# A change to a kernel

A Trainium2 kernel in raw Bass. Each change is traced through the code before it is run; then its result is given, and at the end why.

## The inputs

From the reference program:

~~~python
kernel_name = 'mk_flamingo_gated_d1_seqx_r4_1e1a6c'
~~~

The reference program's inputs, by name, type and shape:

~~~text
x: float32 [8, 256, 512]
ctx_2048: float32 [8, 256, 512]
g_xattn: float32 [1]
g_ffn: float32 [1]
L0_xattn_theta_w: float32 [128, 256]
L0_xattn_theta_b: float32 [128]
L0_xattn_phi_w: float32 [128, 256]
L0_xattn_phi_b: float32 [128]
L0_xattn_g_w: float32 [128, 256]
L0_xattn_g_b: float32 [128]
L0_xattn_ln_gamma: float32 [128, 512]
L0_xattn_ln_beta: float32 [128, 512]
L0_xattn_out_w: float32 [256, 128]
L0_xattn_out_b: float32 [256]
L0_ffn_w1: float32 [2048, 512]
L0_ffn_w2: float32 [2048, 512]
L0_ffn_w3: float32 [512, 2048]
~~~

## The kernel

This version passes the check below.

~~~python
from contextlib import ExitStack
import concourse.bass as bass
from concourse import mybir
F32 = mybir.dt.float32
BF16 = mybir.dt.bfloat16
F32R = mybir.dt.float32r
ALU = mybir.AluOpType
ACT = mybir.ActivationFunctionType
AX_X = mybir.AxisListType.X
P = 128
ROUND = 1.5 * 2.0 ** 23
LN_EPS = 1e-5
RMS_EPS = 1e-6
QUANT_EPS = 1e-5
QMAX = 127.0
class Tally:
    def __init__(self, sem):
        self.sem, self.n = sem, 0
    def inc(self, ins):
        ins.then_inc(self.sem, 1)
        self.n += 1
    def wait(self, eng):
        eng.wait_ge(self.sem, self.n)
def gated_cross_attention_bitffn(nc, x, ctx_in, gates_in, biases_in, theta_wt, phi_wt, g_wt, gamma, beta, out_wt, w1t, w2t, w3t,
                                 out):
    B, D, T = x.shape
    L = theta_wt.shape[1]
    FF = w1t.shape[1]
    DH = D // P
    TC = T // P
    NT = B * DH
    NU = NT // 2
    KI = T // P
    KF = FF // P
    FC = FF // 512
    WCOLS = KI * FF
    WCH = WCOLS // 4
    WP = WCOLS // 8
    HF = FF // 2
    assert L == P and D == 2 * P and T == 512 and B == 8 and FC == 4 and KF * T == WCOLS
    x_v = x.rearrange("b (h p) t -> b p h t", p=P)
    c_v = ctx_in.rearrange("b (h p) t -> b p h t", p=P)
    out_v = out.rearrange("b (h p) t -> p (b h) t", p=P)
    w_views = [w1t.rearrange("(k p) f -> p k f", p=P), w2t.rearrange("(k p) f -> p k f", p=P),
               w3t.rearrange("(k p) o -> p k o", p=P)]
    with ExitStack() as ctx:
        def sb(name, shape, dt=F32):
            return ctx.enter_context(nc.sbuf_tensor(name, shape, dt))
        def ps(name, shape, dt=F32):
            return ctx.enter_context(nc.psum_tensor(name, shape, dt))
        def sem(name):
            return ctx.enter_context(nc.semaphore(name))
        stage = sb("stage", [P, 2 * WCOLS])
        wq = sb("wq", [P, 3 * WCOLS], BF16)
        x2 = sb("x2", [P, NT * T])
        c_sb = sb("c_sb", [P, 2, DH, T])
        xn = sb("xn", [P, DH, T])
        th = sb("th", [P, 2, T], F32R)
        ph = sb("ph", [P, 2, T], F32R)
        gs = sb("gs", [P, 2, T])
        prob = sb("prob", [P, 2, TC, T])
        probT = sb("probT", [P, 2, T])
        hn = sb("hn", [P, T])
        theta_w = sb("theta_w", [P, DH, L])
        phi_w = sb("phi_w", [P, DH, L])
        g_w = sb("g_w", [P, DH, L])
        out_w = sb("out_w", [P, D])
        gam = sb("gam", [P, T])
        bet = sb("bet", [P, T])
        biases = sb("biases", [P, 3 + DH])
        gates = sb("gates", [P, 2])
        tg = sb("tg", [P, 2])
        ident = sb("ident", [P, P])
        identb = sb("identb", [P, P], BF16)
        avg = sb("avg", [P, P])
        neground = sb("neground", [P, 1])
        neghalf = sb("neghalf", [P, 2])
        xst = sb("xst", [P, DH, 6])
        xmv = sb("xmv", [P, DH, 2])
        xve = sb("xve", [P, DH])
        xrs = sb("xrs", [P, DH])
        nmax = sb("nmax", [P, TC])
        esum = sb("esum", [P, TC])
        rsum = sb("rsum", [P, TC])
        tst = sb("tst", [P, 6])
        tmv = sb("tmv", [P, 2])
        tsc = sb("tsc", [P, 8])
        wsum = sb("wsum", [P, 3, 8])
        wpart = sb("wpart", [P, 1])
        wmt = sb("wmt", [P, 1])
        winv = sb("winv", [P, 1])
        fk = sb("fk", [P, 3])
        y_odd = sb("y_odd", [P, 2, T])
        fst_u = sb("fst", [P, 2, 2, 6])
        fmv_u = sb("fmv", [P, 2, 2, 2])
        fsc_u = sb("fsc", [P, 2, 12, 2])
        s12 = sb("s12", [P, 2, 2, 2])
        m2 = sb("m2", [P, 2])
        ssq = sb("ssq", [P, 2])
        hsc = sb("hsc", [P, 8])
        dq = sb("dq", [P, 4])
        S1 = WCOLS
        y_sb = [stage[:, S1:S1 + WP].rearrange("p (k t) -> p k t", k=2), y_odd]
        xq = stage[:, S1 + WP:S1 + WP + T].bitcast(BF16)
        xT = [stage[:, S1 + WP + (1 + k) * T:S1 + WP + (2 + k) * T].bitcast(BF16) for k in range(2)]
        sil = [stage[:, S1 + WP + (3 + k) * T:S1 + WP + (4 + k) * T] for k in range(3)]
        h_sb = [stage[:, S1 + (4 + 2 * k) * WP:S1 + (6 + 2 * k) * WP] for k in range(2)]
        hq = [prob[:, k, 0:2].rearrange("p a t -> p (a t)").bitcast(BF16) for k in range(2)]
        hT = [prob[:, k, 2:4].rearrange("p a t -> p (a t)").bitcast(BF16) for k in range(2)]
        xo = [stage[:, 4 * WP + k * T:4 * WP + (k + 1) * T] for k in range(2)]
        junk = xn[:, :, :].rearrange("p h t -> p (h t)")
        banks = [ps(f"bank{n}", [P, 512]) for n in range(8)]
        b_th, b_ph, b_g, b_tx, b_at, b_st = banks[0], banks[1], banks[2], banks[3], banks[6], banks[7]
        b_pt = [banks[4], banks[5]]
        def b_sc(i, c):
            return banks[(4, 5, 6, 2)[c] if i == 0 else (0, 1, 0, 2)[c]]
        b_dn = [banks[3], banks[7]]
        pair0, pair1, pair2 = (banks[0], banks[1]), (banks[2], banks[6]), (banks[4], banks[5])
        def up_banks(n):
            if n < 8:
                return (pair0, pair1, pair0, pair2, pair0, pair2, pair0, pair2)[n]
            return (pair1, pair0, pair2)[(n - 8) % 3]
        (consts_loaded, theta_w_loaded, phi_w_loaded, g_w_loaded, small_loaded, ident_made, gates_ready, xvar_ready, xrstd_ready, xn_ready, cb_made,
         xc_made, proj_done, th_ready, ph_ready, g_ready, thl_ready, phl_ready, sc_done, smax_ready, exp_done, rsum_ready,
         pnorm_ready, pT_done, pT_ready, tx_done, lmean_ready, mu_done, dev_ready, var_done, txvar_ready, txrstd_ready,
         gam_done, hn_ready, z_ready, out_done, x2_ready, wabs_done, wpart_ready, wtot_done, winv_ready, wround_done,
         wq_done) = [sem(n) for n in (
            "consts_loaded", "theta_w_loaded", "phi_w_loaded", "g_w_loaded", "small_loaded", "ident_made", "gates_ready", "xvar_ready",
            "xrstd_ready", "xn_ready", "cb_made", "xc_made", "proj_done", "th_ready", "ph_ready", "g_ready", "thl_ready",
            "phl_ready", "sc_done", "smax_ready", "exp_done", "rsum_ready", "pnorm_ready", "pT_done", "pT_ready", "tx_done",
            "lmean_ready", "mu_done", "dev_ready", "var_done", "txvar_ready", "txrstd_ready", "gam_done", "hn_ready",
            "z_ready", "out_done", "x2_ready", "wabs_done", "wpart_ready", "wtot_done", "winv_ready", "wround_done",
            "wq_done")]
        x_loaded = [sem(f"x_loaded{b}") for b in range(B)]
        c_loaded = [sem(f"c_loaded{s}") for s in range(2)]
        w_loaded = [[sem(f"w_loaded{k}{c}") for c in range(4)] for k in range(2)]
        (fvar_ready, y_ready, fr_ready, fqs_ready, xq_ready, s12_ready, up1_done, up2_done,
         sil_done, hm_done, sq_done, hms_ready, hr_ready, qs_ready, hq_ready, dn_done, xo_ready, tail_a_ready, tail_q_ready,
         tail_t_done, tail_T_ready) = [sem(n) for n in (
            "fvar_ready", "y_ready", "fr_ready", "fqs_ready", "xq_ready", "s12_ready",
            "up1_done", "up2_done", "sil_done", "hm_done", "sq_done", "hms_ready", "hr_ready", "qs_ready", "hq_ready",
            "dn_done", "xo_ready", "tail_a_ready", "tail_q_ready", "tail_t_done", "tail_T_ready")]
        tail_q1_ready, tail_T1_ready = sem("tail_q1_ready"), sem("tail_T1_ready")
        xT_loaded = [sem(f"xT_loaded{k}") for k in range(2)]
        hT_loaded = [[sem(f"hT_loaded{k}{h}") for h in range(2)] for k in range(2)]
        xo_free = [sem(f"xo_free{k}") for k in range(2)]
        dve_chain, pool_chain = sem("dve_chain"), sem("pool_chain")
        NSMALL, NCONST = 2, 3
        block = ctx.enter_context(nc.Block())
        def piece(k, p):
            at = (k % 2) * WCOLS + p * WP
            return stage[:, at:at + WP]
        @block.sync
        def _(sp):
            def load_x(b):
                sp.dma_start(x2[:, 2 * b * T:2 * (b + 1) * T].rearrange("p (h t) -> p h t", h=DH), x_v[b])\
                    .then_inc(x_loaded[b], 16)
            def load_c(b):
                if b >= 2:
                    sp.wait_ge(xc_made, 2 * (b - 1))
                sp.dma_start(c_sb[:, b % 2], c_v[b]).then_inc(c_loaded[b % 2], 16)
            def load_weight(k, c):
                n = w_views[k].shape[1] // 4
                if k == 2:
                    sp.wait_ge(wq_done, 2 * c + 2)
                dst = stage[:, (k % 2) * WCOLS + c * WCH:(k % 2) * WCOLS + (c + 1) * WCH]
                sp.dma_start(dst.rearrange("p (k f) -> p k f", k=n), w_views[k][:, n * c:n * (c + 1), :])\
                    .then_inc(w_loaded[k % 2][c], 16)
            load_x(0)
            load_c(0)
            load_x(1)
            load_c(1)
            for c in range(4):
                load_weight(0, c)
            for dst, src in ((gam[:, :], gamma), (bet[:, :], beta), (out_w[:, :], out_wt)):
                sp.dma_start(dst, src).then_inc(consts_loaded, 16)
            load_x(2)
            load_weight(1, 0)
            load_weight(1, 1)
            load_c(2)
            load_weight(1, 2)
            load_weight(1, 3)
            load_x(3)
            load_c(3)
            load_x(4)
            load_x(5)
            load_c(4)
            load_x(6)
            load_x(7)
            load_weight(2, 0)
            load_c(5)
            load_weight(2, 1)
            load_weight(2, 2)
            load_c(6)
            load_weight(2, 3)
            load_c(7)
            def turn_x(u):
                sp.wait_ge(xq_ready, u + 1)
                if u >= 2:
                    sp.wait_ge(up2_done, 8 * (u - 1))
                sp.dma_start_transpose(xT[u % 2].rearrange("p (n r) -> p n r", r=P), xq).then_inc(xT_loaded[u % 2], 16)
            def turn_h(t):
                for half in range(2):
                    sp.wait_ge(hq_ready, 2 * t + half + 1)
                    if t >= 2 and half == 0:
                        sp.wait_ge(dn_done, t - 1)
                    lo, hi = half * HF, (half + 1) * HF
                    sp.dma_start_transpose(hT[t % 2][:, lo:hi].rearrange("p (n r) -> p n r", r=P), hq[t % 2][:, lo:hi])\
                        .then_inc(hT_loaded[t % 2][half], 16)
            def store(t):
                sp.wait_ge(xo_ready, t + 1)
                sp.dma_start(out_v[:, t:t + 1, :], xo[t % 2].rearrange("p (k t) -> p k t", k=1))\
                    .then_inc(xo_free[t % 2], 16)
            turn_x(0)
            turn_x(1)
            for t in range(1, NT):
                turn_h(t - 1)
                if t % 2 == 0 and t // 2 + 1 < NU:
                    turn_x(t // 2 + 1)
                if t >= 3:
                    store(t - 3)
            for t in range(NT - 3, NT):
                store(t)
            for k in range(2):
                sp.wait_ge(xo_free[k], 16 * NU)
        @block.gpsimd
        def _(pool):
            G = nc.gpsimd
            link = Tally(pool_chain)
            G.memset(ident[:, :], 0.0).then_inc(ident_made, 1)
            G.memset(identb[:, :], 0.0).then_inc(ident_made, 1)
            G.memset(avg[:, :], 1.0 / P).then_inc(ident_made, 1)
            G.memset(neghalf[:, :], -0.5).then_inc(ident_made, 1)
            G.memset(neground[:, :], -ROUND).then_inc(ident_made, 1)
            pool.wait_ge(ident_made, 5)
            for m in (ident, identb):
                G.affine_select(out=m[:, :], in_=m[:, :], compare_op=ALU.not_equal, fill=1.0, base=0,
                                pattern=[[-1, P]], channel_multiplier=1).then_inc(ident_made, 1)
            def power(dst, src):
                return G.tensor_tensor(dst, src, neghalf[:, 0:src.shape[1]], ALU.pow)
            def x_root(i):
                pool.wait_ge(xvar_ready, 2 * i + 2)
                if i >= 1:
                    pool.wait_ge(xn_ready, 2 * i)
                link.inc(G.tensor_scalar(xve[:, :], xmv[:, :, 1], LN_EPS, 1.0, ALU.add, ALU.mult))
                link.wait(pool)
                power(xrs[:, :], xve[:, :]).then_inc(xrstd_ready, 1)
            def tx_root(i):
                pool.wait_ge(txvar_ready, i + 1)
                power(tsc[:, 5:6], tsc[:, 4:5]).then_inc(txrstd_ready, 1)
            def normalise(i):
                pool.wait_ge(rsum_ready, i + 1)
                for c in range(TC):
                    G.tensor_scalar(prob[:, i % 2, c], prob[:, i % 2, c], rsum[:, c:c + 1], 1.0, ALU.mult, ALU.mult)\
                        .then_inc(pnorm_ready, 1)
            def gated_context(i):
                if i < 2:
                    pool.wait_ge(gates_ready, 1)
                pool.wait_ge(proj_done, 3 * i + 1)
                for o in range(DH):
                    at = c_sb[:, i % 2, o]
                    G.tensor_scalar(at, at, biases[:, 3 + o:4 + o], tg[:, 0:1], ALU.add, ALU.mult).then_inc(cb_made, 1)
            def weight_round(k, p):
                if p == 0:
                    pool.wait_ge(winv_ready, k + 1)
                G.tensor_scalar(piece(k, p), piece(k, p), winv[:, 0:1], ROUND, ALU.mult, ALU.add).then_inc(wround_done, 1)
            def rounds(k, lo, hi):
                for p in range(lo, hi):
                    weight_round(k, p)
            def prep_root(u):
                fmv, fsc = fmv_u[:, u % 2], fsc_u[:, u % 2]
                pool.wait_ge(fvar_ready, 2 * u + 2)
                link.inc(G.tensor_scalar(fsc[:, 0], fmv[:, :, 1], LN_EPS, 1.0, ALU.add, ALU.mult))
                link.wait(pool)
                link.inc(power(fsc[:, 1], fsc[:, 0]))
                link.wait(pool)
                link.inc(G.tensor_tensor(fsc[:, 4], fmv[:, :, 1], fsc[:, 1], ALU.mult))
                link.wait(pool)
                link.inc(G.tensor_tensor(fsc[:, 5], fsc[:, 4], fsc[:, 1], ALU.mult))
                link.wait(pool)
                link.inc(G.tensor_scalar(fsc[:, 2], fsc[:, 5], RMS_EPS, 1.0, ALU.add, ALU.mult))
                link.wait(pool)
                link.inc(power(fsc[:, 3], fsc[:, 2]))
                link.wait(pool)
                G.tensor_tensor(fsc[:, 7], fsc[:, 1], fsc[:, 3], ALU.mult).then_inc(fr_ready, 1)
            def prep_quant(u):
                y, fsc = y_sb[u % 2], fsc_u[:, u % 2]
                pool.wait_ge(fqs_ready, u + 1)
                for k in range(2):
                    link.inc(G.tensor_scalar(y[:, k], y[:, k], fsc[:, 11, k:k + 1], ROUND, ALU.mult, ALU.add))
                if u >= 1:
                    pool.wait_ge(xT_loaded[(u - 1) % 2], 16 * ((u - 1) // 2 + 1))
                link.wait(pool)
                G.tensor_scalar(xq, y[:, :, :].rearrange("p k t -> p (k t)"), -ROUND, 1.0, ALU.add, ALU.mult)\
                    .then_inc(xq_ready, 1)
            def root_h(t):
                pool.wait_ge(sq_done, 2 * t + 2)
                link.inc(G.tensor_tensor(hsc[:, 1:2], ssq[:, 0:1], ssq[:, 1:2], ALU.add))
                link.wait(pool)
                hms = G.tensor_scalar(hsc[:, 2:3], hsc[:, 1:2], 1.0 / FF, RMS_EPS, ALU.mult, ALU.add)
                hms.then_inc(hms_ready, 1)
                pool.wait_ge(hms_ready, t + 1)
                if t >= 1:
                    pool.wait_ge(qs_ready, t)
                power(hsc[:, 3:4], hsc[:, 2:3]).then_inc(hr_ready, 1)
            def quant_h(t):
                if t < 2:
                    pool.wait_ge(pT_done, 4 * (B - 1 + t))
                pool.wait_ge(qs_ready, t + 1)
                h = h_sb[t % 2]
                for half in range(2):
                    part = h[:, half * HF:(half + 1) * HF]
                    link.inc(G.tensor_scalar(part, part, hsc[:, 5:6], ROUND, ALU.mult, ALU.add))
                for half in range(2):
                    lo, hi = half * HF, (half + 1) * HF
                    if t >= 2:
                        pool.wait_ge(hT_loaded[t % 2][half], 16 * (t // 2))
                    pool.wait_ge(pool_chain, link.n - 1 + half)
                    G.tensor_scalar(hq[t % 2][:, lo:hi], h[:, lo:hi], -ROUND, 1.0, ALU.add, ALU.mult).then_inc(hq_ready, 1)
            x_root(0)
            gated_context(0)
            x_root(1)
            for i in range(1, B):
                normalise(i - 1)
                gated_context(i)
                if i + 1 < B:
                    x_root(i + 1)
                if i >= 2:
                    tx_root(i - 2)
                if i >= 6:
                    prep_root(i - 6)
                if i == 2:
                    rounds(0, 0, 4)
                elif i == 3:
                    rounds(0, 4, 8)
                elif i == 4:
                    rounds(1, 0, 4)
                elif i == 5:
                    rounds(1, 4, 8)
                elif i == 7:
                    prep_quant(0)
                    rounds(2, 0, 3)
                    prep_quant(1)
            normalise(B - 1)
            tx_root(B - 2)
            rounds(2, 3, 8)
            root_h(0)
            tx_root(B - 1)
            quant_h(0)
            for t in range(2, NT):
                u = t // 2 + 1
                root_h(t - 1)
                if t == 2:
                    prep_root(2)
                quant_h(t - 1)
                if t % 2 == 0 and u < NU:
                    prep_quant(u)
                if t % 2 == 1 and u + 1 < NU:
                    prep_root(u + 1)
            root_h(NT - 1)
        @block.scalar
        def _(act):
            A = nc.scalar
            def load_projection(dst, src, loaded):
                act.dma_start(dst[:, :, :], src.rearrange("(h p) l -> p h l", p=P)).then_inc(loaded, 16)
            load_projection(theta_w, theta_wt, theta_w_loaded)
            act.dma_start(biases[:, :], biases_in).then_inc(small_loaded, 16)
            act.dma_start(gates[:, :], gates_in.rearrange("(a n) -> a n", a=1).to_broadcast([P, 2]))\
                .then_inc(small_loaded, 16)
            load_projection(phi_w, phi_wt, phi_w_loaded)
            load_projection(g_w, g_wt, g_w_loaded)
            act.wait_ge(small_loaded, 16 * NSMALL)
            A.activation(tg[:, :], gates[:, :], ACT.Tanh).then_inc(gates_ready, 1)
            def weight_abs(k, p):
                if p % 2 == 0:
                    act.wait_ge(w_loaded[k % 2][p // 2], 16 * (k // 2 + 1))
                at = k * WCOLS + p * WP
                A.activation(wq[:, at:at + WP], piece(k, p), ACT.Abs, accum_out=wsum[:, k, p:p + 1]).then_inc(wabs_done, 1)
            def weight_sign(k, p):
                act.wait_ge(wround_done, 8 * k + p + 1)
                at = k * WCOLS + p * WP
                A.activation(wq[:, at:at + WP], piece(k, p), ACT.Sign, bias=neground[:, 0:1]).then_inc(wq_done, 1)
            M, S = weight_abs, weight_sign
            weight_work = {
                0: (None, None, None, None, (M, 0, 0), (M, 0, 1), None),
                1: ((M, 0, 2), (M, 0, 3), (M, 0, 4), None, (M, 0, 5), (M, 0, 6), (M, 0, 7)),
                2: ((M, 1, 0), (M, 1, 1), (M, 1, 2), (M, 1, 3), (M, 1, 4), (M, 1, 5), (M, 1, 6)),
                3: ((M, 1, 7), None, (S, 0, 0), (S, 0, 1), (S, 0, 2), None, (S, 0, 3)),
                4: ((S, 0, 4), (S, 0, 5), (S, 0, 6), (S, 0, 7), (M, 2, 0), (M, 2, 1), (M, 2, 2)),
                5: ((S, 1, 0), (S, 1, 1), (S, 1, 2), (S, 1, 3), (M, 2, 3), (M, 2, 4), (M, 2, 5)),
                6: ((S, 1, 4), (S, 1, 5), (S, 1, 6), (S, 1, 7), (M, 2, 6), (M, 2, 7), None),
                7: (None,) * 7,
            }
            def slot(i, n):
                if weight_work[i][n] is not None:
                    step, k, p = weight_work[i][n]
                    step(k, p)
            def theta_high(i):
                act.wait_ge(proj_done, 3 * i + 1)
                A.activation(th[:, 0], b_th[:, :], ACT.Identity, bias=biases[:, 0:1]).then_inc(th_ready, 1)
            def phi_high(i):
                act.wait_ge(proj_done, 3 * i + 2)
                A.activation(ph[:, 0], b_ph[:, :], ACT.Identity, bias=biases[:, 1:2]).then_inc(ph_ready, 1)
            def g_copy(i):
                act.wait_ge(proj_done, 3 * i + 3)
                A.copy(gs[:, i % 2], b_g[:, :]).then_inc(g_ready, 1)
            def relu(i):
                act.wait_ge(hn_ready, i + 1)
                A.activation(hn[:, :], hn[:, :], ACT.Relu).then_inc(z_ready, 1)
            def p_copy(i, c):
                act.wait_ge(pT_done, 4 * i + c + 1)
                A.copy(probT[:, c % 2], b_pt[c % 2][:, :]).then_inc(pT_ready, 1)
            def exp(i, c):
                act.wait_ge(smax_ready, 4 * i + c + 1)
                A.activation(prob[:, i % 2, c], b_sc(i, c)[:, :], ACT.Exp, bias=nmax[:, c:c + 1],
                             accum_out=esum[:, c:c + 1]).then_inc(exp_done, 1)
            def center(u):
                act.wait_ge(fvar_ready, 2 * u + 2)
                if u >= 2:
                    act.wait_ge(xq_ready, u - 1)
                for k in range(2):
                    A.activation(y_sb[u % 2][:, k], x2[:, (2 * u + k) * T:(2 * u + k + 1) * T], ACT.Identity, scale=-1.0,
                                 bias=fmv_u[:, u % 2, k, 0:1]).then_inc(y_ready, 1)
            def silu(t, c):
                n, u, k = 4 * t + c, t // 2, t % 2
                if c == 0 and k == 0:
                    act.wait_ge(s12_ready, 2 * u + 2)
                if n >= 3:
                    act.wait_ge(hm_done, n - 2)
                act.wait_ge(up1_done, n + 1)
                A.activation(sil[n % 3], up_banks(n)[0][:, :], ACT.Silu, scale=s12[:, u % 2, 0, k:k + 1]).then_inc(sil_done, 1)
            def square(t, half):
                act.wait_ge(hm_done, 4 * t + 2 * half + 2)
                if half == 0 and t >= 1:
                    act.wait_ge(hms_ready, t)
                A.activation(junk, h_sb[t % 2][:, half * HF:(half + 1) * HF], ACT.Square,
                             accum_out=ssq[:, half:half + 1]).then_inc(sq_done, 1)
            for i in range(B):
                slot(i, 0)
                slot(i, 1)
                theta_high(i)
                slot(i, 2)
                phi_high(i)
                slot(i, 3)
                g_copy(i)
                if i >= 1:
                    p_copy(i - 1, 0)
                    p_copy(i - 1, 1)
                exp(i, 0)
                if i >= 2:
                    relu(i - 2)
                slot(i, 4)
                exp(i, 1)
                if i >= 1:
                    p_copy(i - 1, 2)
                slot(i, 5)
                if i == B - 1:
                    center(1)
                exp(i, 2)
                if i >= 1:
                    p_copy(i - 1, 3)
                slot(i, 6)
                if i == B - 2:
                    center(0)
                exp(i, 3)
            silu(0, 0)
            weight_sign(2, 0)
            silu(0, 1)
            p_copy(B - 1, 0)
            p_copy(B - 1, 1)
            relu(B - 2)
            p_copy(B - 1, 2)
            square(0, 0)
            p_copy(B - 1, 3)
            weight_sign(2, 1)
            weight_sign(2, 2)
            silu(0, 2)
            weight_sign(2, 3)
            silu(0, 3)
            weight_sign(2, 4)
            square(0, 1)
            silu(1, 0)
            weight_sign(2, 5)
            silu(1, 1)
            relu(B - 1)
            square(1, 0)
            weight_sign(2, 6)
            silu(1, 2)
            weight_sign(2, 7)
            silu(1, 3)
            square(1, 1)
            center(2)
            for t in range(2, NT):
                u = t // 2 + 2
                silu(t, 0)
                silu(t, 1)
                square(t, 0)
                silu(t, 2)
                silu(t, 3)
                square(t, 1)
                if t % 2 == 1 and u < NU:
                    center(u)
            act.wait_ge(tail_a_ready, 1)
            for half in range(1):
                act.wait_ge(hT_loaded[1][half], 16 * (NU - 1))
            A.activation(hq[1][:, 0:HF], h_sb[1][:, 0:HF], ACT.Identity, bias=neground[:, 0:1]).then_inc(tail_q_ready, 1)
            act.wait_ge(tail_t_done, 1)
            A.copy(hT[1][:, 0:HF], banks[0][:, :].bitcast(BF16)).then_inc(tail_T_ready, 1)
        @block.vector
        def _(dve):
            V = nc.vector
            link = Tally(dve_chain)
            def x_tile(t):
                return x2[:, t * T:(t + 1) * T]
            def x_stats(b, o):
                if o == 0:
                    dve.wait_ge(x_loaded[b], 16)
                link.inc(V.bn_stats(xst[:, o], x_tile(2 * b + o)))
                if o == DH - 1:
                    link.wait(dve)
                    if b >= 1:
                        dve.wait_ge(xrstd_ready, b)
                    for k in range(DH):
                        V.bn_aggr(xmv[:, k], xst[:, k]).then_inc(xvar_ready, 1)
            def x_norm(b):
                dve.wait_ge(xvar_ready, 2 * b + 2)
                dve.wait_ge(xrstd_ready, b + 1)
                if b >= 1:
                    dve.wait_ge(proj_done, 3 * b)
                for o in range(DH):
                    V.tensor_scalar(xn[:, o], x_tile(2 * b + o), xmv[:, o, 0:1], xrs[:, o:o + 1], ALU.subtract, ALU.mult)\
                        .then_inc(xn_ready, 1)
            def residual(b):
                for o in range(DH):
                    dve.wait_ge(cb_made, 2 * b + o + 1)
                    V.tensor_tensor(x_tile(2 * b + o), c_sb[:, b % 2, o], x_tile(2 * b + o), ALU.add).then_inc(xc_made, 1)
            def low_part(i, dst, bank, column, high_ready, low_ready):
                dve.wait_ge(high_ready, i + 1)
                V.scalar_tensor_tensor(dst[:, 1], bank[:, :], biases[:, column:column + 1], dst[:, 0],
                                       ALU.add, ALU.subtract).then_inc(low_ready, 1)
            def row_max(i, c):
                dve.wait_ge(sc_done, 4 * i + c + 1)
                V.tensor_reduce(nmax[:, c:c + 1], b_sc(i, c)[:, :], AX_X, ALU.max, negate=True).then_inc(smax_ready, 1)
            def sum_inverse(i):
                dve.wait_ge(exp_done, 4 * i + 4)
                if i >= 1:
                    dve.wait_ge(pnorm_ready, 4 * i)
                V.reciprocal(rsum[:, :], esum[:, :]).then_inc(rsum_ready, 1)
            def tx_mean(i):
                dve.wait_ge(tx_done, i + 1)
                link.inc(V.bn_stats(tst[:, :], b_tx[:, :]))
                link.wait(dve)
                link.inc(V.bn_aggr(tmv[:, :], tst[:, :]))
                link.wait(dve)
                V.tensor_scalar(tsc[:, 0:1], tmv[:, 0:1], biases[:, 2:3], None, ALU.add).then_inc(lmean_ready, 1)
            def tx_dev(i):
                dve.wait_ge(mu_done, i + 1)
                dve.wait_ge(lmean_ready, i + 1)
                link.inc(V.tensor_scalar(tsc[:, 2:3], b_st[:, 0:1], tsc[:, 0:1], None, ALU.subtract))
                link.inc(V.tensor_scalar(tsc[:, 1:2], b_st[:, 0:1], -1.0, biases[:, 2:3], ALU.mult, ALU.add))
                dve.wait_ge(dve_chain, link.n - 1)
                V.tensor_scalar(tsc[:, 3:4], tsc[:, 2:3], tsc[:, 2:3], tmv[:, 1:2], ALU.mult, ALU.add).then_inc(dev_ready, 1)
            def tx_var(i):
                dve.wait_ge(var_done, i + 1)
                V.tensor_scalar(tsc[:, 4:5], b_st[:, 1:2], LN_EPS, None, ALU.add).then_inc(txvar_ready, 1)
            def tx_gamma(i):
                if i >= 1:
                    dve.wait_ge(out_done, 2 * i)
                link.wait(dve)
                V.scalar_tensor_tensor(hn[:, :], b_tx[:, :], tsc[:, 1:2], gam[:, :], ALU.add, ALU.mult).then_inc(gam_done, 1)
            def tx_norm(i):
                dve.wait_ge(txrstd_ready, i + 1)
                dve.wait_ge(gam_done, i + 1)
                V.scalar_tensor_tensor(hn[:, :], hn[:, :], tsc[:, 5:6], bet[:, :], ALU.mult, ALU.add).then_inc(hn_ready, 1)
            def add_out(i, o):
                dve.wait_ge(out_done, 2 * i + o + 1)
                dve.wait_ge(xc_made, 2 * i + o + 1)
                V.scalar_tensor_tensor(x_tile(2 * i + o), b_at[:, :], tg[:, 0:1], x_tile(2 * i + o), ALU.mult, ALU.add)\
                    .then_inc(x2_ready, 1)
            def weight_part(k):
                dve.wait_ge(wabs_done, 8 * k + 8)
                V.tensor_reduce(wpart[:, :], wsum[:, k], AX_X, ALU.add).then_inc(wpart_ready, 1)
            def weight_scale(k):
                dve.wait_ge(wtot_done, k + 1)
                link.inc(V.tensor_scalar(wmt[:, :], b_st[:, 4:5], 1.0 / WCOLS, QUANT_EPS, ALU.mult, ALU.max))
                link.wait(dve)
                link.inc(V.tensor_scalar(fk[:, k:k + 1], wmt[:, :], 1.0 / QMAX, tg[:, 1:2] if k == 2 else -1.0, ALU.mult, ALU.mult))
                if k >= 1:
                    dve.wait_ge(wround_done, 8 * k)
                V.reciprocal(winv[:, :], wmt[:, :]).then_inc(winv_ready, 1)
            def row_stats(u):
                if u >= 1:
                    dve.wait_ge(x2_ready, 4 * (u // 2) + 4 if u % 2 else 4 * (u // 2) + 2)
                for k in range(2):
                    link.inc(V.bn_stats(fst_u[:, u % 2, k], x_tile(2 * u + k)))
            def prep_mean(u):
                link.wait(dve)
                for k in range(2):
                    V.bn_aggr(fmv_u[:, u % 2, k], fst_u[:, u % 2, k]).then_inc(fvar_ready, 1)
            def prep_max(u, k):
                dve.wait_ge(y_ready, 2 * u + 1 + k)
                link.inc(V.tensor_reduce(fsc_u[:, u % 2, 6, k:k + 1], y_sb[u % 2][:, k], AX_X, ALU.max,
                                         apply_absolute_value=True))
            def prep_scale(u):
                fsc = fsc_u[:, u % 2]
                dve.wait_ge(fr_ready, u + 1)
                link.wait(dve)
                link.inc(V.tensor_tensor(fsc[:, 8], fsc[:, 6], fsc[:, 7], ALU.mult))
                link.wait(dve)
                link.inc(V.tensor_scalar(fsc[:, 9], fsc[:, 8], QUANT_EPS, None, ALU.max))
                link.wait(dve)
                link.inc(V.reciprocal(fsc[:, 10], fsc[:, 9]))
                V.tensor_scalar(s12[:, u % 2, 0], fsc[:, 9], fk[:, 0:1], None, ALU.mult).then_inc(s12_ready, 1)
                V.tensor_scalar(s12[:, u % 2, 1], fsc[:, 9], fk[:, 1:2], None, ALU.mult).then_inc(s12_ready, 1)
                link.wait(dve)
                V.scalar_tensor_tensor(fsc[:, 11], fsc[:, 10], QMAX, fsc[:, 7], ALU.mult, ALU.mult).then_inc(fqs_ready, 1)
            def hmul(t, c):
                n, u, k = 4 * t + c, t // 2, t % 2
                dve.wait_ge(up2_done, n + 1)
                dve.wait_ge(sil_done, n + 1)
                if c == 0 and k == 0:
                    dve.wait_ge(s12_ready, 2 * u + 2)
                if c == 0 and t >= 2:
                    dve.wait_ge(hq_ready, 2 * (t - 1))
                V.scalar_tensor_tensor(h_sb[k][:, c * 512:(c + 1) * 512], up_banks(n)[1][:, :], s12[:, u % 2, 1, k:k + 1],
                                       sil[n % 3], ALU.mult, ALU.mult).then_inc(hm_done, 1)
            def absmax(t, half):
                dve.wait_ge(hm_done, 4 * t + 2 * half + 2)
                link.inc(V.tensor_reduce(m2[:, half:half + 1], h_sb[t % 2][:, half * HF:(half + 1) * HF], AX_X, ALU.max,
                                         apply_absolute_value=True))
            def hidden_max(t):
                link.wait(dve)
                link.inc(V.tensor_scalar(hsc[:, 0:1], m2[:, 0:1], m2[:, 1:2], None, ALU.max))
            def hidden_scale(t):
                dve.wait_ge(hr_ready, t + 1)
                link.wait(dve)
                link.inc(V.tensor_scalar(hsc[:, 4:5], hsc[:, 0:1], hsc[:, 3:4], QUANT_EPS, ALU.mult, ALU.max))
                link.wait(dve)
                link.inc(V.reciprocal(hsc[:, 6:7], hsc[:, 4:5]))
                link.inc(V.tensor_scalar(dq[:, t % 4:t % 4 + 1], hsc[:, 4:5], fk[:, 2:3], None, ALU.mult))
                dve.wait_ge(dve_chain, link.n - 1)
                V.scalar_tensor_tensor(hsc[:, 5:6], hsc[:, 6:7], QMAX, hsc[:, 3:4], ALU.mult, ALU.mult).then_inc(qs_ready, 1)
            def down(t):
                dve.wait_ge(dn_done, t + 1)
                if t >= 2:
                    dve.wait_ge(xo_free[t % 2], 16 * (t // 2))
                V.scalar_tensor_tensor(xo[t % 2], b_dn[t % 2][:, :], dq[:, t % 4:t % 4 + 1], x_tile(t), ALU.mult, ALU.add)\
                    .then_inc(xo_ready, 1)
            for o in range(DH):
                x_stats(0, o)
            x_norm(0)
            for i in range(B):
                if i == 1:
                    dve.wait_ge(gates_ready, 1)
                    dve.wait_ge(consts_loaded, 16 * NCONST)
                if i >= 1:
                    sum_inverse(i - 1)
                if i >= 2:
                    tx_mean(i - 2)
                if i >= 3:
                    add_out(i - 3, 1)
                if i + 1 < B:
                    x_stats(i + 1, 0)
                low_part(i, th, b_th, 0, th_ready, thl_ready)
                if i in (2, 4, 7):
                    weight_part({2: 0, 4: 1, 7: 2}[i])
                if i + 1 < B:
                    x_stats(i + 1, 1)
                low_part(i, ph, b_ph, 1, ph_ready, phl_ready)
                if i >= 2:
                    tx_dev(i - 2)
                    tx_gamma(i - 2)
                residual(i)
                row_max(i, 0)
                if i >= 2:
                    tx_var(i - 2)
                if i in (2, 4, 7):
                    weight_scale({2: 0, 4: 1, 7: 2}[i])
                if i == B - 1:
                    prep_max(0, 0)
                    prep_max(0, 1)
                if i >= 2:
                    tx_norm(i - 2)
                row_max(i, 1)
                if i + 1 < B:
                    x_norm(i + 1)
                else:
                    prep_scale(0)
                row_max(i, 2)
                if i == B - 1:
                    prep_max(1, 0)
                    prep_max(1, 1)
                if i >= 2:
                    add_out(i - 2, 0)
                if i == B - 1:
                    prep_scale(1)
                if i == 5:
                    row_stats(0)
                    prep_mean(0)
                elif i == 6:
                    row_stats(1)
                    prep_mean(1)
                row_max(i, 3)
            sum_inverse(B - 1)
            tx_mean(B - 2)
            add_out(B - 3, 1)
            tx_dev(B - 2)
            tx_gamma(B - 2)
            hmul(0, 0)
            tx_var(B - 2)
            hmul(0, 1)
            tx_norm(B - 2)
            absmax(0, 0)
            add_out(B - 2, 0)
            tx_mean(B - 1)
            add_out(B - 2, 1)
            hmul(0, 2)
            tx_dev(B - 1)
            tx_gamma(B - 1)
            hmul(0, 3)
            tx_var(B - 1)
            absmax(0, 1)
            hidden_max(0)
            hmul(1, 0)
            tx_norm(B - 1)
            hidden_scale(0)
            hmul(1, 1)
            absmax(1, 0)
            hmul(1, 2)
            add_out(B - 1, 0)
            hmul(1, 3)
            add_out(B - 1, 1)
            absmax(1, 1)
            hidden_max(1)
            row_stats(2)
            prep_mean(2)
            for t in range(2, NT):
                even, odd = t % 2 == 0 and t // 2 + 1 < NU, t % 2 == 1 and t // 2 + 2 < NU
                hmul(t, 0)
                hidden_scale(t - 1)
                hmul(t, 1)
                if odd:
                    row_stats(t // 2 + 2)
                absmax(t, 0)
                if odd:
                    prep_mean(t // 2 + 2)
                if even:
                    prep_max(t // 2 + 1, 0)
                    prep_max(t // 2 + 1, 1)
                hmul(t, 2)
                if t >= 3:
                    down(t - 3)
                if even:
                    prep_scale(t // 2 + 1)
                hmul(t, 3)
                absmax(t, 1)
                hidden_max(t)
            hidden_scale(NT - 1)
            dve.wait_ge(qs_ready, NT)
            h = h_sb[1]
            V.tensor_scalar(h[:, 0:HF], h[:, 0:HF], hsc[:, 5:6], ROUND, ALU.mult, ALU.add).then_inc(tail_a_ready, 1)
            link.inc(V.tensor_scalar(h[:, HF:], h[:, HF:], hsc[:, 5:6], ROUND, ALU.mult, ALU.add))
            dve.wait_ge(hT_loaded[1][1], 16 * (NU - 1))
            link.wait(dve)
            V.tensor_scalar(hq[1][:, HF:], h[:, HF:], -ROUND, 1.0, ALU.add, ALU.mult).then_inc(tail_q1_ready, 1)
            down(NT - 3)
            dve.wait_ge(tail_t_done, 2)
            V.tensor_copy(hT[1][:, HF:], banks[1][:, :].bitcast(BF16)).then_inc(tail_T1_ready, 1)
            down(NT - 2)
            down(NT - 1)
        @block.tensor
        def _(pe):
            mm, tr = nc.tensor.matmul, nc.tensor.transpose
            def theta(i):
                if i == 0:
                    pe.wait_ge(theta_w_loaded, 16)
                elif i == 1:
                    pe.wait_ge(thl_ready, 1)
                else:
                    pe.wait_ge(exp_done, 4 * i - 1)
                pe.wait_ge(c_loaded[i % 2], 16 * (i // 2 + 1))
                for h in range(DH):
                    last = mm(b_th[:, :], theta_w[:, h], c_sb[:, i % 2, h], start=h == 0, stop=h == DH - 1)
                last.then_inc(proj_done, 1)
            def phi(i):
                if i == 0:
                    pe.wait_ge(phi_w_loaded, 16)
                elif i == 1:
                    pe.wait_ge(phl_ready, 1)
                pe.wait_ge(xn_ready, 2 * i + 2)
                for h in range(DH):
                    last = mm(b_ph[:, :], phi_w[:, h], xn[:, h], start=h == 0, stop=h == DH - 1)
                last.then_inc(proj_done, 1)
            def g(i):
                if i == 0:
                    pe.wait_ge(g_w_loaded, 16)
                else:
                    pe.wait_ge(exp_done, 4 * i)
                for c in range(TC):
                    for h in range(DH):
                        last = mm(b_g[:, c * P:(c + 1) * P], xn[:, h, c * P:(c + 1) * P], g_w[:, h],
                                  start=h == 0, stop=h == DH - 1)
                last.then_inc(proj_done, 1)
            def scores(i, c):
                if c == 0:
                    pe.wait_ge(thl_ready, i + 1)
                    pe.wait_ge(phl_ready, i + 1)
                elif c == 2 and i >= 1:
                    pe.wait_ge(exp_done, 4 * i + 1)
                elif c == 3:
                    pe.wait_ge(g_ready, i + 1)
                for n, (a, b) in enumerate(((0, 0), (0, 1), (1, 0))):
                    last = mm(b_sc(i, c)[:, :], th[:, a, c * P:(c + 1) * P], ph[:, b], start=n == 0, stop=n == 2)
                last.then_inc(sc_done, 1)
            def turn_p(i, c):
                if i == 0 and c == 0:
                    pe.wait_ge(ident_made, 7)
                if c == 0:
                    pe.wait_ge(pnorm_ready, 4 * i + 4)
                if 4 * i + c >= 2:
                    pe.wait_ge(pT_ready, 4 * i + c - 1)
                for tc in range(TC):
                    last = tr(b_pt[c % 2][:, tc * P:(tc + 1) * P], prob[:, i % 2, tc, c * P:(c + 1) * P], ident[:, :])
                last.then_inc(pT_done, 1)
            def values(i, c):
                pe.wait_ge(pT_ready, 4 * i + c + 1)
                if c == 0 and i >= 1:
                    pe.wait_ge(gam_done, i)
                last = mm(b_tx[:, :], gs[:, i % 2, c * P:(c + 1) * P], probT[:, c % 2], start=c == 0, stop=c == TC - 1)
                if c == TC - 1:
                    last.then_inc(tx_done, 1)
            def out_proj(i, o):
                if i == 0 and o == 0:
                    pe.wait_ge(consts_loaded, 16 * NCONST)
                if i == B - 2 and o == 0:
                    pe.wait_ge(hm_done, 2)
                if 2 * i + o >= 1:
                    pe.wait_ge(x2_ready, 2 * i + o)
                if o == 0:
                    pe.wait_ge(z_ready, i + 1)
                mm(b_at[:, :], out_w[:, o * P:(o + 1) * P], hn[:, :], start=True, stop=True).then_inc(out_done, 1)
            def mean_mm(i, weight=None):
                pe.wait_ge(lmean_ready, i + 1)
                if i >= 1:
                    pe.wait_ge(txvar_ready, i)
                if weight is not None:
                    pe.wait_ge(winv_ready, weight + 1)
                mm(b_st[:, 0:1], avg[:, :], tsc[:, 0:1], start=True, stop=True).then_inc(mu_done, 1)
            def var_mm(i):
                pe.wait_ge(dev_ready, i + 1)
                mm(b_st[:, 1:2], avg[:, :], tsc[:, 3:4], start=True, stop=True).then_inc(var_done, 1)
            def weight_total(k, i):
                pe.wait_ge(wpart_ready, k + 1)
                pe.wait_ge(txvar_ready, i - 1)
                mm(b_st[:, 4:5], avg[:, :], wpart[:, :], start=True, stop=True).then_inc(wtot_done, 1)
            def up(t, c):
                n = 4 * t + c
                if n == 0:
                    pe.wait_ge(exp_done, 4 * B - 1)
                    pe.wait_ge(wq_done, 16)
                elif n == 1:
                    pe.wait_ge(exp_done, 4 * B)
                    pe.wait_ge(x2_ready, 2 * (B - 2))
                elif n == 2:
                    pe.wait_ge(hm_done, 1)
                elif n == 3:
                    pe.wait_ge(pT_ready, 4 * B)
                elif n < 8:
                    pe.wait_ge(hm_done, n - 1)
                elif n == 8:
                    pe.wait_ge(x2_ready, 2 * B)
                else:
                    pe.wait_ge(hm_done, n - 2)
                if c == 0 and t % 2 == 0:
                    pe.wait_ge(xT_loaded[(t // 2) % 2], 16 * (t // 4 + 1))
                turned = xT[(t // 2) % 2]
                for w, (bank, done) in enumerate(zip(up_banks(n), (up1_done, up2_done))):
                    for q in range(KI):
                        at = w * WCOLS + q * FF + c * 512
                        row = ((t % 2) * KI + q) * P
                        last = mm(bank[:, :], turned[:, row:row + P], wq[:, at:at + 512], start=q == 0, stop=q == KI - 1)
                    last.then_inc(done, 1)
            def down(t):
                if t == 0:
                    pe.wait_ge(gam_done, B)
                    pe.wait_ge(wq_done, 24)
                elif t == 1:
                    pe.wait_ge(txvar_ready, B)
                else:
                    pe.wait_ge(xo_ready, t - 1)
                for q in range(KF):
                    if q % (KF // 2) == 0:
                        half = q // (KF // 2)
                        if t < NT - 1:
                            pe.wait_ge(hT_loaded[t % 2][half], 16 * (t // 2 + 1))
                        else:
                            pe.wait_ge((tail_T_ready, tail_T1_ready)[half], 1)
                    at = 2 * WCOLS + q * T
                    last = mm(b_dn[t % 2][:, :], hT[t % 2][:, q * P:(q + 1) * P], wq[:, at:at + T], start=q == 0, stop=q == KF - 1)
                last.then_inc(dn_done, 1)
            for i in range(B):
                theta(i)
                phi(i)
                if i >= 2:
                    mean_mm(i - 2, {3: 0, 5: 1}.get(i))
                g(i)
                if i >= 1:
                    turn_p(i - 1, 0)
                scores(i, 0)
                if i >= 2:
                    var_mm(i - 2)
                if i in (2, 4, 7):
                    weight_total({2: 0, 4: 1, 7: 2}[i], i)
                if i >= 1:
                    turn_p(i - 1, 1)
                    values(i - 1, 0)
                scores(i, 1)
                if i >= 1:
                    turn_p(i - 1, 2)
                    values(i - 1, 1)
                scores(i, 2)
                if i >= 2:
                    out_proj(i - 2, 0)
                if i >= 1:
                    turn_p(i - 1, 3)
                    values(i - 1, 2)
                scores(i, 3)
                if i >= 1:
                    values(i - 1, 3)
                if i >= 2:
                    out_proj(i - 2, 1)
            up(0, 0)
            mean_mm(B - 2, 2)
            up(0, 1)
            var_mm(B - 2)
            turn_p(B - 1, 0)
            turn_p(B - 1, 1)
            values(B - 1, 0)
            turn_p(B - 1, 2)
            values(B - 1, 1)
            out_proj(B - 2, 0)
            turn_p(B - 1, 3)
            values(B - 1, 2)
            values(B - 1, 3)
            out_proj(B - 2, 1)
            up(0, 2)
            up(0, 3)
            mean_mm(B - 1)
            up(1, 0)
            var_mm(B - 1)
            up(1, 1)
            up(1, 2)
            out_proj(B - 1, 0)
            up(1, 3)
            out_proj(B - 1, 1)
            for t in range(2, NT):
                for c in range(FC):
                    up(t, c)
                down(t - 2)
            down(NT - 2)
            for half in range(2):
                pe.wait_ge((tail_q_ready, tail_q1_ready)[half], 1)
                for n in range(KF // 2):
                    at = (half * KF // 2 + n) * P
                    last = tr(banks[half][:, :].bitcast(BF16)[:, n * P:(n + 1) * P], hq[1][:, at:at + P], identb[:, :])
                last.then_inc(tail_t_done, 1)
            down(NT - 1)
def kernel(**inputs):
    import numpy as np
    import concourse.bacc as bacc
    from concourse.bass_utils import run_bass_kernel_spmd
    p = "L0_xattn_"
    arrays = {
        "x": inputs["x"], "ctx_in": inputs["ctx_2048"],
        "gates_in": np.concatenate([inputs["g_xattn"], inputs["g_ffn"]]),
        "biases_in": np.transpose(np.concatenate([inputs[p + n] for n in ("theta_b", "phi_b", "g_b", "out_b")])
                                  .reshape(-1, P)),
        "theta_wt": np.transpose(inputs[p + "theta_w"]), "phi_wt": np.transpose(inputs[p + "phi_w"]),
        "g_wt": np.transpose(inputs[p + "g_w"]),
        "gamma": inputs[p + "ln_gamma"], "beta": inputs[p + "ln_beta"],
        "out_wt": np.transpose(inputs[p + "out_w"]),
        "w1t": np.transpose(inputs["L0_ffn_w1"]), "w2t": np.transpose(inputs["L0_ffn_w2"]),
        "w3t": np.transpose(inputs["L0_ffn_w3"]),
    }
    arrays = {name: np.ascontiguousarray(a) for name, a in arrays.items()}
    nc = bacc.Bacc("TRN2", target_bir_lowering=False, num_devices=1)
    args = [nc.dram_tensor(f"{name}_dram", a.shape, mybir.dt.from_np(a.dtype), kind="ExternalInput").ap()
            for name, a in arrays.items()]
    out = nc.dram_tensor("out_dram", arrays["x"].shape, F32, kind="ExternalOutput").ap()
    gated_cross_attention_bitffn(nc, *args, out)
    r = run_bass_kernel_spmd(nc, [{f"{name}_dram": a for name, a in arrays.items()}], core_ids=[0])
    return r.results[0]["out_dram"]
~~~

## The check

Each version is built for the chip and then run in the instruction-level simulator with its race detector on. The run must end, and the outputs must be finite and agree with the reference within bounds. A version can fail by a data race, a semaphore race, a deadlock, NaN or inf, wrong values, a read of memory that it has not written, or a refusal by the build. The simulator fills memory that was never written with NaN and refuses most reads of bytes that still belong to an earlier tile. The race detector takes semaphore waits and drains, with what follows from them, as order. Queue order serves between TensorE's matmuls and transposes, except in the row-tile case below; on another engine it does not order a compute instruction's write after an earlier compute instruction's read, whatever the distance. It also counts as data races, when nothing orders them, two engines on one PSUM bank and 32-partition quadrant, reads included; two matmuls from different row tiles of one tiling mode into one bank and quadrant; and two Pool instructions in which different Q7 cores both read or both write the same 16 partitions, the cores being counted from each operand's start partition. A wait on an engine's compute instruction covers its earlier compute instructions. Most reads of SBUF or PSUM bytes last written under another tensor's name are refused, padding included.

## Change 1, to the kernel above

~~~diff
--- before.py
+++ after.py
@@ -657,13 +657,15 @@
                     sum_inverse(i - 1)
                 if i >= 2:
                     tx_mean(i - 2)
+                if i in (2, 4, 7):
+                    weight_part({2: 0, 4: 1, 7: 2}[i])
                 if i >= 3:
                     add_out(i - 3, 1)
                 if i + 1 < B:
                     x_stats(i + 1, 0)
                 low_part(i, th, b_th, 0, th_ready, thl_ready)
                 if i in (2, 4, 7):
-                    weight_part({2: 0, 4: 1, 7: 2}[i])
+                    weight_scale({2: 0, 4: 1, 7: 2}[i])
                 if i + 1 < B:
                     x_stats(i + 1, 1)
                 low_part(i, ph, b_ph, 1, ph_ready, phl_ready)
@@ -674,8 +676,6 @@
                 row_max(i, 0)
                 if i >= 2:
                     tx_var(i - 2)
-                if i in (2, 4, 7):
-                    weight_scale({2: 0, 4: 1, 7: 2}[i])
                 if i == B - 1:
                     prep_max(0, 0)
                     prep_max(0, 1)
@@ -851,7 +851,7 @@
                 mm(b_st[:, 1:2], avg[:, :], tsc[:, 3:4], start=True, stop=True).then_inc(var_done, 1)
             def weight_total(k, i):
                 pe.wait_ge(wpart_ready, k + 1)
-                pe.wait_ge(txvar_ready, i - 1)
+                pe.wait_ge(txvar_ready, i - 2)
                 mm(b_st[:, 4:5], avg[:, :], wpart[:, :], start=True, stop=True).then_inc(wtot_done, 1)
             def up(t, c):
                 n = 4 * t + c
@@ -900,17 +900,17 @@
                 last.then_inc(dn_done, 1)
             for i in range(B):
                 theta(i)
+                if i in (2, 4, 7):
+                    weight_total({2: 0, 4: 1, 7: 2}[i], i)
                 phi(i)
                 if i >= 2:
-                    mean_mm(i - 2, {3: 0, 5: 1}.get(i))
+                    mean_mm(i - 2, {2: 0, 4: 1, 7: 2}.get(i))
                 g(i)
                 if i >= 1:
                     turn_p(i - 1, 0)
                 scores(i, 0)
                 if i >= 2:
                     var_mm(i - 2)
-                if i in (2, 4, 7):
-                    weight_total({2: 0, 4: 1, 7: 2}[i], i)
                 if i >= 1:
                     turn_p(i - 1, 1)
                     values(i - 1, 0)
@@ -919,18 +919,18 @@
                     turn_p(i - 1, 2)
                     values(i - 1, 1)
                 scores(i, 2)
-                if i >= 2:
-                    out_proj(i - 2, 0)
                 if i >= 1:
                     turn_p(i - 1, 3)
                     values(i - 1, 2)
+                if i >= 2:
+                    out_proj(i - 2, 0)
                 scores(i, 3)
                 if i >= 1:
                     values(i - 1, 3)
                 if i >= 2:
                     out_proj(i - 2, 1)
             up(0, 0)
-            mean_mm(B - 2, 2)
+            mean_mm(B - 2)
             up(0, 1)
             var_mm(B - 2)
             turn_p(B - 1, 0)
~~~

### Trace

1. Hunks in order.
 - DVE: `weight_part` moves to after `tx_mean(i - 2)`, before `add_out(i - 3, 1)`. It touches wabs_done, wsum, wpart and wpart_ready.
 - DVE: `weight_scale` takes `weight_part`'s old place after the theta `low_part`, and its place after `tx_var` is removed. It touches wtot_done, wround_done, bank 7 column 4, wmt, fk, tg, winv, winv_ready and dve_chain.
 - PE: `weight_total` waits for `txvar_ready` i-2 instead of i-1.
 - PE: `weight_total` moves to between `theta(i)` and `phi(i)`; the `mean_mm` map changes from {3:0, 5:1} to {2:0, 4:1, 7:2}.
 - PE: `out_proj(i - 2, 0)` moves behind `turn_p(i - 1, 3)` and `values(i - 1, 2)`. It touches banks 6, 5 and 3.
 - PE: the tail `mean_mm(B - 2, 2)` loses its winv wait.

2. Can `weight_part` starve? At i=2 it waits wabs_done 8. ACT issues (M,0,7) in slot 6 of i=1, before `exp(1, 3)`, and DVE has already waited for exp_done 8 in `sum_inverse(1)`. At i=4 it needs 16: (M,1,7) is slot 0 of i=3. At i=7 it needs 24: (M,2,7) is slot 5 of i=6, ahead of exp(6,2). All are met. Overwriting wpart needs the PE read finished; `dve.wait_ge(wtot_done, k + 1)` in the previous `weight_scale` closes that.

3. Does the weaker `pe.wait_ge(txvar_ready, i - 2)` let PE write bank 7 beside a DVE read? The Trainium skill's PSUM page makes any two engines on one bank and quadrant a collision.
 - i=2: the threshold is 0, and no DVE read of bank 7 has been issued, since `weight_scale(0)` must wait for wtot_done 1, `tx_dev(0)` must wait for mu_done 1 and `mean_mm(0)` comes later on PE.
 - i=4: threshold 2 means `tx_var(1)` finished, with `tx_dev(1)` before it. The next DVE reads are `weight_scale(1)`, held by wtot_done 2, then `tx_dev(2)`, held by mu_done 3.
 - i=7: threshold 5 means `tx_var(4)` finished; the same reasoning applies.
 The lower number matches the earlier place, ahead of `mean_mm(i - 2)`.

4. Next writer after the column 4 read: `mean_mm(i - 2, ...)` at i=2, 4, 7 now waits winv_ready 1, 2, 3. The reciprocal that increments it follows the wmt operation through `link.wait(dve)`, so the read of `b_st[:, 4:5]` is finished. `var_mm` and every later bank 7 matmul follow on PE. At i=3 and 5 no winv wait is needed any more, and the tail `mean_mm(B - 2)` follows `mean_mm(5, 2)`, which already waited for 3. Each b_st matmul is a lone start=True group, so clearing bits loses no partial sum; column 4's data is consumed before `mean_mm`.

5. Is there a cycle from `mean_mm` waiting on winv before `g(i)`? Take i=4. DVE needs `tx_mean(2)` (tx_done 3 from i=3), weight_part, `add_out(1, 1)` (out_done 4 from PE i=3), `x_stats(5, 0)` (load_x(5), behind only load_c(3)'s xc_made 4), and `low_part` th (th_ready 5, from theta(4), ahead of weight_total). Then `weight_scale(1)` waits wtot_done 2, PE's second item, and wround_done 8. Pool's `rounds(0, 4, 8)` sit in its i=3 behind `tx_root(1)`, needing txvar_ready 2 from DVE i=3. At i=7, wround_done 16 comes from Pool i=5. Nothing needs g(i), var_mm(i-2) or phi(i)'s successors. phi(i) needs xn_ready 2i+2 from DVE i-1. No cycle.

6. winv, wmt and fk: `wround_done, 8 * k` still guards winv from Pool's reads. Rewriting wmt at k=1 after reciprocal(0) is ordered through wtot_done 2, since PE waited winv_ready 1 earlier. The same holds at k=2. The fk values used by `prep_scale(0)` at i=7 are covered by its `link.wait(dve)`.

7. dve_chain: weight_scale's increments now fall between `x_stats(i + 1, 0)` and `(i + 1, 1)`. The latter's `link.wait(dve)` takes the whole count. `tx_dev`'s `link.n - 1` still names its own first of two increments, since both are adjacent. No threshold shifts meaning.

8. `out_proj` later: `turn_p(i-1, 3)` waits pT_ready 4(i-1)+2, so bank 5's `p_copy` is finished. `values(i-1, 2)` waits pT_ready 4(i-1)+3, from ACT after `exp(i, 1)`, which needs `row_max(i, 1)`. DVE reaches that before `add_out(i - 2, 0)`, its first need of the moved matmul. After it, `row_max(i, 3)` needs `scores(i, 3)`, still behind `out_proj(i - 2, 0)` on PE. At i=7 the DVE items before `add_out(5, 0)` are `prep_max(1, .)`, needing ACT `center(1)`, placed before exp(7,2): satisfiable. Bank 6 and hn keep `x2_ready` and `out_done` guards.

9. First reads of avg: weight_total at i=2 follows `pe.wait_ge(ident_made, 7)` in `turn_p(0, 0)` at i=1. Fine. b_dn[1] on bank 7 still waits for txvar_ready B.

10. No fault was found. The riskiest new access is the bank 7 write of `weight_total` ahead of `mean_mm`, with the column 4 read behind it; `txvar_ready` i-2 and the remapped `winv_ready` wait close both sides. The forecast is a pass.

Verdict before the run: it passes the check (chance of passing: 94 in 100).

### Result

The version passed the check.

## Why change 1 passed

A near version failed with a data race:

~~~text
PsumBankConflict: PSUM bank conflict (core 0): DVE READ(bank7) and the earlier PE WRITE(bank7) both use PSUM bank 7, partitions 0-31, and nothing orders them: the earlier instruction is PE instruction #90 and engine DVE is only synchronized with PE instructions through #89.
Prior Instruction I-2649 :  PE Matmult wait:S[txvar_ready]>=0 out=[dt.float32@bank7_set+4:[[512, 128], [1, 1]]] in=[dt.float32@wpart_set:[[1, 128], [1, 1]], dt.float32@avg_set:[[128, 128], [1, 128]]] start_tensor_calc=True stop_tensor_calc=True tile_size=(128, 128) tile_position=(0, 0)  update:S[wtot_done]++1
[cut]
~~~

From that version to this one:

~~~diff
--- before.py
+++ after.py
@@ -658,4 +658,6 @@
                 if i >= 2:
                     tx_mean(i - 2)
+                if i in (2, 4, 7):
+                    weight_part({2: 0, 4: 1, 7: 2}[i])
                 if i >= 3:
                     add_out(i - 3, 1)
@@ -664,5 +666,5 @@
                 low_part(i, th, b_th, 0, th_ready, thl_ready)
                 if i in (2, 4, 7):
-                    weight_part({2: 0, 4: 1, 7: 2}[i])
+                    weight_scale({2: 0, 4: 1, 7: 2}[i])
                 if i + 1 < B:
                     x_stats(i + 1, 1)
@@ -675,6 +677,4 @@
                 if i >= 2:
                     tx_var(i - 2)
-                if i in (2, 4, 7):
-                    weight_scale({2: 0, 4: 1, 7: 2}[i])
                 if i == B - 1:
                     prep_max(0, 0)
@@ -901,7 +901,9 @@
             for i in range(B):
                 theta(i)
+                if i in (2, 4, 7):
+                    weight_total({2: 0, 4: 1, 7: 2}[i], i)
                 phi(i)
                 if i >= 2:
-                    mean_mm(i - 2, {3: 0, 5: 1}.get(i))
+                    mean_mm(i - 2, {2: 0, 4: 1, 7: 2}.get(i))
                 g(i)
                 if i >= 1:
@@ -910,6 +912,4 @@
                 if i >= 2:
                     var_mm(i - 2)
-                if i in (2, 4, 7):
-                    weight_total({2: 0, 4: 1, 7: 2}[i], i)
                 if i >= 1:
                     turn_p(i - 1, 1)
@@ -931,5 +931,5 @@
                     out_proj(i - 2, 1)
             up(0, 0)
-            mean_mm(B - 2, 2)
+            mean_mm(B - 2)
             up(0, 1)
             var_mm(B - 2)
~~~

The delicate place is bank 7. `tx_dev`, `tx_var` and `weight_scale` read it on DVE, and `mean_mm`, `var_mm` and `weight_total` write it on PE. The deciding rule comes from the message and the Trainium skill's PSUM page: two engines on one bank and quadrant need an order, even at different columns.

The near version already waits only for `txvar_ready` i-2, but keeps `weight_total` right after `var_mm(i - 2)`. `tx_var(i - 2)` waits for `var_done` alone, so it may read column 1 while `weight_total` writes column 4. The message shows this at i=2: `txvar_ready]>=0`, an update of `wtot_done`, DVE synchronized through #89 while the write is #90. The DVE instruction is cut; `tx_var(0)` is the likely reader. The kernel before the change had the same place but waited for i-1, which makes `tx_var(i - 2)` finish first.

Here `weight_total` stands before `phi(i)`. Threshold i-2 means every earlier `tx_var` is finished, and `mu_done` holds `tx_dev(i - 2)` until the later `mean_mm`. After the column 4 read, the map `{2: 0, 4: 1, 7: 2}` makes that `mean_mm` wait for `winv_ready`. `weight_scale` had to move ahead of `tx_dev`: left after `tx_var`, it would wait behind `mu_done` while `mean_mm` waited for `winv_ready`, a deadlock (not run).

The trace in hindsight. The forecast was right. Step 3 decided it, with thresholds 0, 2 and 5 at i=2, 4 and 7 and `wtot_done` and `mu_done` holding the next DVE reads; step 4 closed the other side through `winv_ready` 1, 2 and 3. Step 5 tested the deadlock that the new `mean_mm` map could bring and closed it. The pass agrees with the closed doubts on bank 7, on that cycle and on the later `out_proj(i - 2, 0)`; it says nothing of a chip. No second fault was named, and no step rested on left-out lines.

To carry over. When a matmul that shares a PSUM bank is moved and its wait threshold lowered, count at each trip which reads by the other engine that threshold covers and which later wait holds the next read. Then check that the wait added for the next writer does not wait on something queued behind that writer's own result.
